# A change to a kernel

A Trainium2 kernel in raw Bass. Each change is traced through the code before it is run; then its result is given, and at the end why.

## The inputs

From the reference program:

~~~python
kernel_name = 'mk_adaln_d2_jaxref_r8_8c1278'
~~~

The reference program's inputs, by name, type and shape:

~~~text
L0_attn_x: float32 [8, 256, 128]
L0_attn_W_dkv: float32 [128, 32]
L0_attn_W_uk: float32 [32, 512]
L0_attn_W_uv: float32 [32, 512]
L0_attn_W_dq: float32 [128, 64]
L0_attn_W_uq: float32 [64, 512]
L0_attn_W_qr: float32 [64, 256]
L0_attn_W_kr: float32 [128, 32]
L0_attn_W_out: float32 [512, 128]
L0_attn_idx_wq: float32 [128, 256]
L0_attn_idx_wk: float32 [128, 64]
L0_attn_idx_w: float32 [4]
L0_attn_raw_delta: float32 [16]
L0_ffn_wqkv: float32 [2, 128, 1536]
L0_ffn_q_scale: float32 [2, 64]
L0_ffn_k_scale: float32 [2, 64]
L0_ffn_wo: float32 [2, 512, 128]
L0_ffn_ln_g: float32 [2, 128]
L0_ffn_ln_b: float32 [2, 128]
L0_ffn_w1: float32 [2, 128, 682]
L0_ffn_b1: float32 [2, 682]
L0_ffn_w2: float32 [2, 341, 128]
L0_ffn_b2: float32 [2, 128]
L0_c: float32 [8, 128]
L0_wmod: float32 [128, 768]
L1_attn_W_qkv: float32 [384, 128]
L1_attn_b_qkv: float32 [384]
L1_attn_W_out: float32 [128, 128]
L1_attn_b_out: float32 [128]
L1_ffn_gate_w: float32 [16, 128]
L1_ffn_expert_bias: float32 [16]
L1_ffn_w_gate: float32 [16, 128, 128]
L1_ffn_w_up: float32 [16, 128, 128]
L1_ffn_w_down: float32 [16, 128, 128]
L1_ffn_shared_gate_w: float32 [128, 128]
L1_ffn_shared_up_w: float32 [128, 128]
L1_ffn_shared_down_w: float32 [128, 128]
L1_c: float32 [8, 128]
L1_wmod: float32 [128, 768]
~~~

## The kernel

This version passes the check below. Parts that the changes do not touch are left out, as marked.

~~~python
import math
from contextlib import ExitStack
import numpy as np
import concourse.bass as bass
from concourse import mybir
F32 = mybir.dt.float32
BF16 = mybir.dt.bfloat16
U32 = mybir.dt.uint32
ALU = mybir.AluOpType
ACT = mybir.ActivationFunctionType
AX = mybir.AxisListType
P = 128
B, L, D = 8, 256, 128
NB = 2
PASSES = B // NB
NT = NB * L // P
W = NB * L
H, DH, DR, DC, DQ = 8, 64, 32, 32, 64
IH = 4
LW, RANKS = 64, 32
GT = L - LW
GP = 4
NG = GT // GP
GF = DC + 2 * DR
WIN = 64
HID = 341
SETUP = ("weights_loaded", "cols_set", "setup_exp", "c_act_ready", "delta_ready", "delta_sin", "mod_mm", "absorb_mm",
         "setup_done", "dve_setup_step", "act_setup_step")
HC = [128, 128, 85]
E1, TOPK = 16, 8
H1, D1 = 16, 8
WMAX = 192
EXCLUDED, FORWARD, TAKEN = -3.0e38, -1.0e30, -3.4e38
MASKED = -1.0e30
SCALE_A = float(DH + DR) ** -0.5
SCALE_1 = 1.0 / math.sqrt(D1)
ROUTE = 2.826
LN_AND_EXP = "natural_log_exp_and_others"
LN_SHIFT = 65536.0
def shape_constants():
# ... lines 41 to 49 left out
    rank = np.arange(LW, LW + RANKS).astype(f)[None, :] * np.tile(theta, 2)[:, None]
# ... lines 51 to 83 left out
    def __init__(self, eng, sem):
        self.eng, self.sem, self.n = eng, sem, 0
    def mark(self, ins):
        ins.then_inc(self.sem, 1)
        self.n += 1
        return self.n
    def wait(self, n=None):
        self.eng.wait_ge(self.sem, self.n if n is None else n)
    def link(self, ins):
        self.mark(ins)
        self.wait()
def program(nc, A, out, idx_scratch, score_scratch):
    ctx = ExitStack()
    with ctx:
        def sb(name, shape, dt=F32):
            return ctx.enter_context(nc.sbuf_tensor(name, shape, dt))
        done = ctx.enter_context(nc.semaphore("pass_done"))
        go = {n: ctx.enter_context(nc.semaphore("go_" + n)) for n in ("sp", "act", "dve", "pe")}
        sems = {}
        def sig(name):
            if name not in sems:
                sems[name] = ctx.enter_context(nc.semaphore(name))
            return sems[name]
        SAf = sb("SAf", [P, 4096])
        loads = []
        def weight(name, shape, src=None):
            t = sb("w_" + name, shape)
            loads.append((t[tuple(slice(None) for _ in shape)], A[name] if src is None else src))
            return t
        ident = weight("ident", [P, P])
# ... lines 114 to 150 left out
        gathT = region[:, parts[0]:parts[1]].rearrange("p (b g c) -> p b g c", b=NB, g=NG)
        pdiag = region[:, parts[1]:parts[2]].rearrange("p (g t h) -> p g t h", g=NG, t=GP)
        gsc = region[:, parts[2]:parts[3]].rearrange("p (i n) -> p i n", i=3)
        xg = region[:, parts[3]:parts[4]].rearrange("p (i n) -> p i n", i=3)
# ... lines 155 to 184 left out
        w_vo = sb("w_vo", [DC, H, D])
        w_vo4 = sb("w_vo4", [P, 2, D])
# ... lines 187 to 192 left out
        mod = sb("mod", [P, 12, NB])
        cqT = sb("cqT", [DQ, W])
        kvsrc = sb("kvsrc", [P, NT, GF])
        ckv_b = sb("ckv_b", [P, NB, DC])
        ckv_c = sb("ckv_c", [LW, NB, DC])
# ... lines 198 to 200 left out
        kaT = sb("kaT", [P, W])
# ... lines 202 to 218 left out
        oTa = kto[:, 3072:4096].rearrange("p (i n) -> p i n", i=2)
# ... lines 220 to 227 left out
        og = wide[0:DC, 0:GT * H].rearrange("p (t h) -> p t h", h=H)
# ... lines 229 to 236 left out
        PT = sb("PT", [P, 4, 512])
# ... lines 238 to 247 left out
        ps = ctx.enter_context(nc.psum_tensor("ps", [P, 8, 512], F32))
        def pass_end(eng, name):
            eng.drain().then_inc(done, 1)
            eng.wait_ge(go[name], 1)
            eng.sem_clear(go[name])
        def cols(k):
            return slice(P * k, P * k + P)
        def bcols(b):
            return slice(L * b, L * b + L)
        def keys(T):
            return P if T == 0 else WMAX
        def key_cols(b, T):
            return slice(L * b, L * b + P) if T == 0 else slice(L * b + LW, L * b + L)
        def SA(T, width):
            return SAf[:, 2048 * T:2048 * T + H * width].rearrange("p (h n) -> p h n", h=H)
        def bc(ap, axis, n):
            v = ap.unsqueeze(axis)
            shape = list(v.shape)
            shape[axis] = n
            return v.broadcast_to(shape)
        q_tmp = [[PT[:, 2 * s + i // 2, 256 * (i % 2):256 * (i % 2) + 256] for i in range(4)] for s in range(2)]
        ls1, rl1 = (t[:, 0:8, :].rearrange("p u h -> p (u h)") for t in (ls, rl))
        def probs1(u):
            return SAf[:, 1024 * (u % 4):1024 * (u % 4) + 1024].rearrange("p (e n) -> p e n", e=4)
        def turned_copy1(eng, u, which, done_):
            z = 2 * u + which
            eng.wait_ge(sig("l1_turned"), z + 1)
            if u >= 2:
                eng.wait_ge(sig("l1_pv"), u - 1)
            if which == 0:
                ins = eng.activation(PT[:, z % 4, :], ps[:, 4 + z % 3, :], ACT.Copy)
            else:
                ins = eng.tensor_copy(PT[:, z % 4, :], ps[:, 4 + z % 3, :])
            ins.then_inc(sig(done_), 1)
        SCORE_BANKS = {0: [(0, (0, 2, 4, 6)), (1, (1, 3, 5, 7))],
                       1: [(0, (0, 2)), (1, (1, 3)), (2, (4, 6)), (3, (5, 7))]}
        SCORE_BANKS_2 = {0: [(0, (0, 1, 2, 3)), (1, (4, 5, 6, 7))],
                         1: [(i, (2 * i, 2 * i + 1)) for i in range(4)]}
        UNITS = {0: [(0, 0), (4, 0)], 1: [(0, 0), (0, 1), (4, 0), (4, 1)]}
        UNITS_BEFORE = [0, 2, 6, 8]
        block = ctx.enter_context(nc.Block())
        @block.sync
        def _(sp):
            for dst, src in loads:
                sp.dma_start(dst, src).then_inc(sig("weights_loaded"), 16)
            for dst, src in rows:
                n = dst.shape[-1] if len(dst.shape) == 2 else dst.shape[1] * dst.shape[2]
                flat = dst[:, :] if len(dst.shape) == 2 else dst[:, :, :].rearrange("p a n -> p (a n)")
                sp.dma_start(flat, src.to_broadcast([P, n])).then_inc(sig("weights_loaded"), 16)
            with sp.Fori(0, PASSES) as it:
                src = A["x"][bass.ds(NB * it, NB), :, :].rearrange("b (t p) d -> p (b t) d", p=P)
                sp.dma_start(x_tok[:, :, :], src).then_inc(sig("x_loaded"), 16)
                for b in range(NB):
                    sp.wait_ge(sig("top_ready"), 2 * b + 2)
                    first = LW * RANKS
                    sp.dma_start(idx_scratch[b, 0:first].rearrange("(p r) -> p r", r=RANKS),
                                 topb[LW:P, 2 * b, :]).then_inc(sig(f"idx_saved{b}"), 16)
                    sp.dma_start(idx_scratch[b, first:].rearrange("(p r) -> p r", r=RANKS),
                                 topb[:, 2 * b + 1, :]).then_inc(sig(f"idx_saved{b}"), 16)
                    sp.wait_ge(sig(f"idx_saved{b}"), 32)
                    sp.dma_start(idxb[b], idx_scratch[b:b + 1, :].to_broadcast([P, GT * RANKS]))\
                      .then_inc(sig(f"idx_spread{b}"), 16)
                for b in range(NB):
                    for n in range(3):
                        sp.wait_ge(sig("gsc_ready"), 3 * b + n + 1)
                        to = score_scratch[b, n, :].rearrange("(m q c) -> q m c", q=4, c=512)
                        sp.dma_start(to, gsc[:, n, :]).then_inc(sig("gsc_saved"), 16)
                    for n in range(3):
                        sp.wait_ge(sig("gsc_saved"), 48 * (b + 1))
                        T, p0 = (0, LW) if n == 0 else (1, LW * (n - 1))
                        if n == 0 and b == 0:
                            sp.wait_ge(sig("hot_ready"), 2 * NB)
                        if n == 0 and b > 0:
                            sp.wait_ge(sig("pt_mm"), 6 * b)
                            sp.wait_ge(sig("xg_loaded"), 192 * b)
                        dst = SA(T, keys(T) + RANKS)
                        for t in range(GP):
                            own = score_scratch[b, n, :].rearrange("(t h g u r) -> t u g h r", t=GP, h=H, g=16, u=GP)
                            sp.dma_start(dst[p0 + t:p0 + LW:GP, :, keys(T):], own[t, t])\
                              .then_inc(sig(f"gsc_back{T}"), 16)
                    for T in range(2):
                        sp.wait_ge(sig("att_prob"), 2 * b + T + 1)
                        for n in ([0] if T == 0 else [1, 2]):
                            p0 = LW if n == 0 else LW * (n - 1)
                            for t in range(GP):
                                sp.dma_start(xg[:, n, RANKS * t:RANKS * t + RANKS],
                                             SA(T, keys(T) + RANKS)[p0 + t:p0 + LW:GP, :, keys(T):])\
                                  .then_inc(sig("xg_loaded"), 16)
                sp.wait_ge(sig("a_out"), 2 * NB)
                for i in range(3):
                    sp.dma_start(experts[:, i, :, :], A["experts"][:, i, :, :]).then_inc(sig("experts_loaded"), 16)
                sp.wait_ge(sig("y_ready"), 1)
                dst = out[bass.ds(NB * it, NB), :, :].rearrange("b (t p) d -> p (b t) d", p=P)
                sp.dma_start(dst, y_tok[:, :, :]).then_inc(sig("y_stored"), 16)
                sp.wait_ge(sig("y_stored"), 16)
                pass_end(sp, "sp")
        @block.vector
        def _(dve):
# ... lines 346 to 401 left out
            with dve.Fori(0, PASSES) as it:
                st = Steps(dve, sig("dve_step"))
                st.link(dve.tensor_copy(mod[:, :, :], modT[:, :, bass.ds(NB * it, NB)]))
                def layernorm(n, src, modulate, nout):
                    dve.wait_ge(sig("ln_mean"), n + 1)
                    dve.tensor_tensor(xc, src, ps[:, 0, :], ALU.subtract).then_inc(sig("ln_centered"), 1)
                    dve.wait_ge(sig("ln_centered"), n + 1)
                    dve.wait_ge(sig("ln_rstd"), n + 1)
                    st.link(dve.tensor_tensor(xc, xc, rstd, ALU.mult))
                    modulate()
                def by_batch(c, s, dst):
                    def go_():
                        for b in range(NB):
                            dve.tensor_scalar(dst[:, bcols(b)], xc[:, bcols(b)], mod[:, c, b:b + 1], mod[:, s, b:b + 1],
                                              ALU.mult, ALU.add).then_inc(sig("ln_out"), 1)
                    return go_
                def tile_max(a, T, width, factor):
                    st.link(dve.tensor_reduce(mx[:, a % 4, :], SA(T, width)[:, :, :], AX.X, ALU.max))
                    if factor is None:
                        ins = dve.tensor_scalar(nb[:, a % 4, :], mx[:, a % 4, :], -SCALE_A, None, ALU.mult)
                    else:
                        ins = dve.scalar_tensor_tensor(nb[:, a % 4, :], mx[:, a % 4, :], -1.0, factor, ALU.mult, ALU.mult)
                    ins.then_inc(sig("att_bias"), 1)
                def tile_scores(a, T, width, mask):
                    dve.wait_ge(sig("att_mm"), a + 1)
                    n, off = keys(T), P * T
                    for bank, heads in (SCORE_BANKS if a < 4 else SCORE_BANKS_2)[T]:
                        k = len(heads)
                        ins = dve.tensor_tensor(
                            SA(T, width)[:, heads[0]:heads[-1] + 1:heads[1] - heads[0], 0:n],
                            ps[:, bank, 0:k * n].rearrange("p (h n) -> p h n", h=k),
                            bc(mask[:, off:off + n], 1, k), ALU.add)
                    ins.then_inc(sig("att_evac"), 1)
                    dve.wait_ge(sig("att_evac"), a + 1)
                def tile_norm(a, T, width):
                    dve.wait_ge(sig("att_exp"), a + 1)
                    st.link(dve.reciprocal(rl[:, a % 4, :], ls[:, a % 4, :]))
                    v = SA(T, width)[:, :, :]
                    dve.tensor_tensor(v, v, bc(rl[:, a % 4, :], 2, width), ALU.mult).then_inc(sig("att_prob"), 1)
                def tile_pt(a, T):
                    for u in range(len(UNITS[T])):
                        if u % 2:
                            dve.wait_ge(sig("pt_mm"), 12 * (a // 4) + UNITS_BEFORE[a % 4] + u + 1)
                            rows_ = P if UNITS[T][u][1] == 0 else LW
                            dve.tensor_copy(PT[0:rows_, u, :], ps[0:rows_, 4 + u % 3, :]).then_inc(sig("pt_dve"), 1)
                dve.wait_ge(sig("xT_copied"), 1)
                layernorm(0, xT[:, :], by_batch(1, 0, hT), 2)
                dve.wait_ge(sig("kr_abs"), 1)
# ... lines 450 to 459 left out
                st.mark(dve.tensor_scalar(kvsrc[:, :, 64:80], kvsrc[:, :, 48:64], -1.0, None, ALU.mult))
                dve.tensor_copy(kvsrc[:, :, 80:96], kvsrc[:, :, 32:48]).then_inc(sig("kvsrc_ready"), 1)
                dve.wait_ge(sig("kvsrc_ready"), 1)
                for b in range(NB):
# ... lines 464 to 488 left out
                for b in range(NB):
# ... lines 490 to 492 left out
                    else:
                        dve.wait_ge(sig("kv_split"), 5)
                    dve.tensor_scalar(hot0[:, :], idxb[b], source[:, 0:1], None, ALU.is_equal).then_inc(sig("hot_ready"), 1)
                    dve.tensor_scalar(hot1[:, :], idxb[b][:, 2 * LW * RANKS:], source[:, 1:2], None, ALU.is_equal)\
                       .then_inc(sig("hot_ready"), 1)
                    dve.wait_ge(sig("hot_ready"), 2 * b + 2)
                    if b > 0:
                        dve.wait_ge(sig("gscore_mm"), 3 * b)
# ... lines 501 to 503 left out
                        dve.tensor_tensor(gath[:, 512 * g:512 * g + 512].rearrange("p (t r) -> p t r", r=RANKS),
                                          ps[0:GF, 2 + g % 2, :].rearrange("p (t r) -> p t r", r=RANKS),
                                          bc(rank_tab[:, :], 1, 16), ALU.mult).then_inc(sig("gath_evac"), 1)
                for b in range(NB):
                    if b > 0:
                        dve.wait_ge(sig("xg_loaded"), 192 * b)
                        dve.wait_ge(sig("pt_mm"), 6 * b)
                        dve.wait_ge(sig("gsc_back0"), 64 * b)
                        dve.wait_ge(sig("gsc_back1"), 128 * b)
                    st.link(dve.memset(SA(0, P + RANKS)[0:LW, :, P:], MASKED))
                    for T in range(2):
                        a = 2 * b + T
                        tile_scores(a, T, keys(T) + RANKS, mask_a)
                        dve.wait_ge(sig(f"gsc_back{T}"), 64 * (1 + T) * (b + 1))
                        tile_max(a, T, keys(T) + RANKS, None)
                    for T in range(2):
                        tile_norm(2 * b + T, T, keys(T) + RANKS)
                    for T in range(2):
                        tile_pt(2 * b + T, T)
                    dve.wait_ge(sig("a_out"), 2 * b + 2)
                    xb = xT[:, bcols(b)]
                    st.link(dve.scalar_tensor_tensor(xb, ps[:, 4, 0:L], mod[:, 2, b:b + 1], xb, ALU.mult, ALU.add))
                    xl = xT[:, L * b + LW:L * b + L]
                    dve.scalar_tensor_tensor(xl, ps[:, 5, 0:GT], mod[:, 2, b:b + 1], xl, ALU.mult, ALU.add)\
                       .then_inc(sig("x_updated"), 1)
                dve.wait_ge(sig("x_updated"), 2)
                layernorm(1, xT[:, :], by_batch(4, 3, fT), 4)
                dve.wait_ge(sig("ln_out"), 4)
                def shift(n):
                    v = fT[:, :].rearrange("p (b t) -> p b t", b=NB)
                    dve.tensor_copy(sh[0:64, :, :], v[0:64, :, :]).then_inc(sig("shifted"), 1)
                    dve.tensor_copy(sh[64:P, :, 1:L], v[64:P, :, 0:L - 1]).then_inc(sig("shifted"), 1)
                    dve.wait_ge(sig("shifted"), 2 * n + 2)
                for l in range(2):
                    shift(2 * l)
                    for k in range(NT):
                        T = k % 2
# ... lines 541 to 582 left out
                    def affine():
                        dve.tensor_scalar(hT[:, :], xc, ln_gb[:, l, 0:1], ln_gb[:, l, 1:2], ALU.mult, ALU.add)\
                           .then_inc(sig("ln_out"), 1)
# ... lines 586 to 621 left out
                    dve.tensor_tensor(xT[:, bcols(b)], xT[:, bcols(b)], xc[:, bcols(b)], ALU.add).then_inc(sig("x_updated"), 1)
# ... lines 623 to 660 left out
        def _(act):
# ... lines 662 to 672 left out
            with act.Fori(0, PASSES) as it:
                st = Steps(act, sig("act_step"))
                act.preload_act_table_set(LN_AND_EXP)
                act.wait_ge(sig("x_turned"), 1)
                act.activation(xT[:, :], ps[:, 0, :], ACT.Copy).then_inc(sig("xT_copied"), 1)
                def layernorm(n):
                    act.wait_ge(sig("ln_centered"), n + 1)
                    act.activation(sq, xc, ACT.Square).then_inc(sig("ln_squared"), 1)
                    act.wait_ge(sig("ln_var"), n + 1)
                    st.link(act.activation(rstd, ps[:, 1, :], ACT.Ln, bias=eps_col[:, :]))
                    act.activation(rstd, rstd, ACT.Exp, scale=-0.5).then_inc(sig("ln_rstd"), 1)
                def tile_exp(a, T, width, scale):
                    act.wait_ge(sig("att_bias"), a + 1)
                    for h in range(H):
                        v = SA(T, width)[:, h, :]
                        ins = act.activation(v, v, ACT.Exp, bias=nb[:, a % 4, h:h + 1],
                                             scale=SCALE_A if scale is None else scale[:, h:h + 1],
                                             accum_out=ls[:, a % 4, h:h + 1])
                    ins.then_inc(sig("att_exp"), 1)
                def tile_pt(a, T):
                    for u in range(0, len(UNITS[T]), 2):
                        act.wait_ge(sig("pt_mm"), 12 * (a // 4) + UNITS_BEFORE[a % 4] + u + 1)
                        act.activation(PT[:, u, :], ps[:, 4 + u % 3, :], ACT.Copy).then_inc(sig("pt_act"), 1)
                def tile_out(a, dst):
                    act.wait_ge(sig("att_pv"), a + 1)
                    n = dst.shape[1]
                    act.activation(dst[:, :, cols(a % 4)], ps[:, 7, 0:n * P].rearrange("p (i n) -> p i n", i=n), ACT.Copy)\
                       .then_inc(sig("o_copied"), 1)
                layernorm(0)
                for i, (dst, bank) in enumerate(((kiT, 3), (qiT[:, 0, :], 4), (qiT[:, 1, :], 5))):
                    act.wait_ge(sig("a_proj"), i + 1)
                    act.activation(dst, ps[:, bank, :], ACT.Copy).then_inc(sig("a_copied"), 1)
                act.wait_ge(sig("a_proj"), 4)
                act.activation(cqT[:, :], ps[0:DQ, 2, :], ACT.Copy).then_inc(sig("a_copied"), 1)
                act.wait_ge(sig("kv_proj"), 1)
                kvp = ps[:, 6, 0:NT * (DC + DR)].rearrange("p (k n) -> p k n", k=NT)
# ... lines 709 to 719 left out
                act.wait_ge(sig("kaT_turned"), 1)
                act.activation(kaT[:, :], ps[:, 7, :], ACT.Copy).then_inc(sig("ka_copied"), 1)
                def query_parts(k):
                    q_abs, q_mu = q_tmp[k % 2][0:2]
# ... lines 724 to 732 left out
                    lat = ps[:, k % 2, 0:256].rearrange("p (h n) -> p h n", h=H)
                    act.activation(qa[k % 2][:, :, 0:DC], lat, ACT.Copy).then_inc(sig("q_latent"), 1)
                    act.activation(qb[k % 2][:, :, 0:DC], lat, ACT.Copy).then_inc(sig("q_latent"), 1)
                query_parts(0)
                for k in range(NT):
# ... lines 738 to 743 left out
                    for i in range(2):
                        src = ps[0:GF, 3 + i, :].rearrange("p (h t) -> p t h", h=4)[:, p0:P, :]
                        act.activation(qbT[:, k // 2, t0:t1, 4 * i:4 * i + 4], src, ACT.Copy).then_inc(sig("qb_copied"), 1)
                for b in range(NB):
                    if b > 0:
                        act.wait_ge(sig("gsc_saved"), 48 * b)
                    for n in range(3):
                        act.wait_ge(sig("gathT_mm"), 3 * b + n + 1)
                        act.activation(gathT[:, b, 16 * n:16 * n + 16, :],
                                       ps[:, (3 * b + n) % 2, :].rearrange("p (j c) -> p j c", c=DC), ACT.Copy)\
                           .then_inc(sig("gathT_ready"), 1)
                        act.wait_ge(sig("gscore_mm"), 3 * b + n + 1)
                        act.activation(gsc[:, n, :], ps[:, 5 + n, :], ACT.Copy).then_inc(sig("gsc_ready"), 1)
                for b in range(NB):
                    for T in range(2):
                        tile_exp(2 * b + T, T, keys(T) + RANKS, None)
                    for T in range(2):
                        tile_pt(2 * b + T, T)
                        tile_out(2 * b + T, oTa)
                    act.wait_ge(sig("xg_turned"), b + 1)
                    act.wait_ge(sig("pdiag_zero"), 1)
                    for t in range(GP):
                        part = slice(RANKS * t, RANKS * t + RANKS)
                        act.activation(pdiag[part, :, t, :], ps[part, 0, 0:3 * P].rearrange("p (j h) -> p j h", h=H),
                                       ACT.Copy).then_inc(sig("pdiag_ready"), 1)
                    for n in range(3):
                        act.wait_ge(sig("og_mm"), 3 * b + n + 1)
                        act.activation(og[:, 64 * n:64 * n + 64, :],
                                       ps[0:DC, 1 + n, :].rearrange("p (t h) -> p t h", h=H), ACT.Copy)\
                           .then_inc(sig("og_ready"), 1)
                layernorm(1)
                for l in range(2):
                    def values(b, c):
                        act.wait_ge(sig("v_mm"), 6 * l + 3 * b + c + 1)
                        r = LW if c == 2 else P
                        act.activation(vt[0:r, b, c, :], ps[0:r, 4 + c % 2, :], ACT.Copy).then_inc(sig("v_copied"), 1)
                    def squares(k):
                        m = NT * l + k
                        act.wait_ge(sig("qk_mm"), m + 1)
                        if k >= 2:
                            act.wait_ge(sig("ssq_ready"), m - 1)
                        act.activation(SAf[:, 1024 * (k % 2):1024 * (k % 2) + 1024]
                                       .rearrange("p (s n) -> p s n", s=2),
                                       ps[:, 2 * (k % 2):2 * (k % 2) + 2, :], ACT.Square).then_inc(sig("qk_squared"), 1)
                    squares(0)
                    for k in range(NT):
# ... lines 790 to 802 left out
                        qt = ps[:, 6, :].rearrange("p (i n) -> p i n", i=4)
                        act.activation(q_half[0:DH, :, 0, cols(k)], qt[0:DH], ACT.Copy).then_inc(sig("q_copied"), 1)
                        act.activation(q_half[DH:P, :, 1, cols(k)], qt[DH:P], ACT.Copy).then_inc(sig("q_copied"), 1)
                        act.activation(kT[:, :, cols(k)], ps[:, 7, :].rearrange("p (i n) -> p i n", i=4), ACT.Copy)\
# ... lines 807 to 864 left out
        def _(pe):
# ... lines 866 to 886 left out
            with pe.Fori(0, PASSES) as it:
# ... lines 888 to 891 left out
                def layernorm(n, src):
                    mm(ps[:, 0, :], mean_mat[:, :], src, start=True, stop=True).then_inc(sig("ln_mean"), 1)
                    pe.wait_ge(sig("ln_squared"), n + 1)
                    mm(ps[:, 1, :], mean_mat[:, :], sq, start=True, stop=True).then_inc(sig("ln_var"), 1)
                def tile_scores(a, T, kk):
                    b, k = (a % 4) // 2, a % 4
                    n = keys(T)
                    for bank, heads in SCORE_BANKS[T]:
                        for j, h in enumerate(heads):
                            r = slice(DH * (h % 2), DH * (h % 2) + DH)
                            last = mm(ps[:, bank, n * j:n * j + n], qaT[r, h // 2, cols(k)], kk(r, h, key_cols(b, T)),
                                      start=True, stop=True)
                    last.then_inc(sig("att_mm"), 1)
                def tile_pt(a, T, width):
                    for u, (h0, c) in enumerate(UNITS[T]):
                        first, n = (0, P) if c == 0 else (P, LW)
                        if u == 3:
                            pe.wait_ge(sig("pt_act"), pt_act(a) + 1)
                        for i in range(4):
                            last = pe.transpose(ps[0:n, 4 + u % 3, P * i:P * i + P],
                                                SA(T, width)[:, h0 + i, first:first + n], ident[:, :])
                        last.then_inc(sig("pt_mm"), 1)
                def pt_act(a):
                    return 6 * (a // 4) + UNITS_BEFORE[a % 4] // 2
                def tile_pv(a, T, m, lhs):
                    per = P // m
                    chunks = 1 + T
                    if a > 0:
                        pe.wait_ge(sig("o_copied"), a)
                    for h in range(H):
                        for c in range(chunks):
                            u = (h // 4) * chunks + c
                            who = "pt_act" if u % 2 == 0 else "pt_dve"
                            if h % 4 == 0:
                                pe.wait_ge(sig(who), pt_act(a) + u // 2 + 1)
                            n = P if c == 0 else LW
                            q = m * (h % per)
                            last = mm(ps[q:q + m, 7, P * (h // per):P * (h // per) + P], lhs(h, c),
                                      PT[0:n, u, P * (h % 4):P * (h % 4) + P], start=(c == 0), stop=(c == chunks - 1))
                    last.then_inc(sig("att_pv"), 1)
                pe.wait_ge(sig("xT_copied"), 1)
                layernorm(0, xT[:, :])
# ... lines 934 to 962 left out
                def queries_raw(k):
                    if k >= 2:
                        pe.wait_ge(sig("q2_log"), 2 * k - 2)
                        pe.wait_ge(sig("q_latent"), 2 * k - 2)
                    mm(ps[:, k % 2, 0:H * DC], cqT[:, cols(k)], w_q2[:, 0:H * DC], start=True, stop=True)
                    mm(ps[:, 5 + k % 2, 0:H * DR], cqT[:, cols(k)], w_q2[:, H * DC:], start=True, stop=True)\
                      .then_inc(sig("q2_mm"), 1)
# ... lines 970 to 1015 left out
                        last.then_inc(sig("gathT_mm"), 1)
                pe.wait_ge(sig("gathT_ready"), 6)
                pe.wait_ge(sig("ka_copied"), 1)
                for b in range(NB):
                    for T in range(2):
                        a = 2 * b + T
                        if a > 0:
                            pe.wait_ge(sig("att_evac"), a)
                        if b > 0:
                            pe.wait_ge(sig("pdiag_ready"), 4 * b)
                            pe.wait_ge(sig("og_ready"), 3 * b)
                            pe.wait_ge(sig("x_updated"), b)
                        tile_scores(a, T, lambda r, h, c: kaT[r, c])
                    for T in range(2):
                        a = 2 * b + T
                        pe.wait_ge(sig("att_prob"), a + 1)
                        if a > 0:
                            pe.wait_ge(sig("att_pv"), a)
                        tile_pt(a, T, keys(T) + RANKS)
                        lat = {(0, 0): kvsrc[:, 2 * b, 0:DC], (1, 0): ckv_b[:, b, :], (1, 1): ckv_c[:, b, :]}
                        tile_pv(a, T, DC, lambda h, c: lat[T, c])
                    pe.wait_ge(sig("xg_loaded"), 192 * (b + 1))
                    pe.wait_ge(sig("att_evac"), 2 * b + 2)
                    for n in range(3):
                        last = pe.transpose(ps[:, 0, P * n:P * n + P], xg[:, n, :], ident[:, :])
                    last.then_inc(sig("xg_turned"), 1)
                    pe.wait_ge(sig("pdiag_ready"), 4 * b + 4)
                    for n in range(3):
                        for j in range(16 * n, 16 * n + 16):
                            c0 = RANKS * (j - 16 * n)
                            last = mm(ps[0:DC, 1 + n, c0:c0 + GP * H], gathT[:, b, j, :],
                                      pdiag[:, j, :, :].rearrange("p t h -> p (t h)"), start=True, stop=True)
                        last.then_inc(sig("og_mm"), 1)
                    pe.wait_ge(sig("o_copied"), 2 * b + 2)
                    pe.wait_ge(sig("og_ready"), 3 * b + 3)
                    for i in range(2):
                        last = mm(ps[:, 4, 0:L], w_vo4[:, i, :], oTa[:, i, bcols(b)], start=(i == 0), stop=(i == 1))
                    last.then_inc(sig("a_out"), 1)
                    for h in range(H):
                        last = mm(ps[:, 5, 0:GT], w_vo[:, h, :], og[:, :, h], start=(h == 0), stop=(h == H - 1))
                    last.then_inc(sig("a_out"), 1)
                pe.wait_ge(sig("x_updated"), 2)
                layernorm(1, xT[:, :])
                for l in range(2):
                    pe.wait_ge(sig("shifted"), 4 * l + 2)
                    def values(b, c):
                        n = 6 * l + 3 * b + c
                        if n > 0:
                            pe.wait_ge(sig("v_copied"), n)
                        first, m = ((0, P), (LW, P), (L - LW, LW))[c]
                        mm(ps[0:m, 4 + c % 2, :], sh[:, b, first:first + m], wqkv[:, l, 1024:], start=True, stop=True)\
                          .then_inc(sig("v_mm"), 1)
                    def queries_keys(k):
                        m = NT * l + k
                        if k >= 2:
                            pe.wait_ge(sig("qk_ready"), m - 1)
                            pe.wait_ge(sig("qk_squared"), m - 1)
                        x = sh[:, k // 2, P * (k % 2):P * (k % 2) + P]
                        bank = 2 * (k % 2)
                        mm(ps[:, bank, :], x, wqkv[:, l, 0:512], start=True, stop=True)
                        mm(ps[:, bank + 1, :], x, wqkv[:, l, 512:1024], start=True, stop=True).then_inc(sig("qk_mm"), 1)
# ... lines 1077 to 1097 left out
                    def scores0(a, T):
                        k, n = a % 4, keys(T)
                        for h in range(H):
                            bank, j = (h // 4, h % 4) if T == 0 else (h // 2, h % 2)
                            last = mm(ps[:, bank, n * j:n * j + n], q_half[:, h // 2, h % 2, cols(k)],
                                      kT[:, h // 2, key_cols(k // 2, T)], start=True, stop=True)
                        last.then_inc(sig("att_mm"), 1)
                    def values0(a, T):
                        b = (a % 4) // 2
                        tile_pv(a, T, DH, lambda h, c: vt[0:(P if c == 0 else LW), b, T + c, DH * h:DH * h + DH])
# ... lines 1108 to 1146 left out
                def scores1(u):
                    k = u // 4
                    pe.wait_ge(sig("q_own"), u + 1)
                    if u >= 2:
                        pe.wait_ge(sig("l1_exp"), u - 1)
                    for e in range(4):
                        last = mm(ps[:, 2 * (u % 2) + e // 2, L * (e % 2):L * (e % 2) + L], q_own[:, u % 4, e, :],
                                  k1T[:, bcols(k // 2)], start=True, stop=True)
                    last.then_inc(sig("l1_mm"), 1)
                def turn1(u):
                    pe.wait_ge(sig("l1_exp"), u + 1)
                    for z in (2 * u, 2 * u + 1):
                        if z >= 3:
                            pe.wait_ge(sig("l1_pt_act" if (z - 3) % 2 == 0 else "l1_pt_dve"), (z - 3) // 2 + 1)
                        for i in range(4):
                            e, c = 2 * (z % 2) + i // 2, i % 2
                            last = pe.transpose(ps[:, 4 + z % 3, P * i:P * i + P], probs1(u)[:, e, P * c:P * c + P], ident[:, :])
                        last.then_inc(sig("l1_turned"), 1)
                def values1(u):
                    k, g = u // 4, u % 4
                    pe.wait_ge(sig("l1_pt_act"), u + 1)
                    pe.wait_ge(sig("l1_pt_dve"), u + 1)
                    for e in range(4):
                        for c in range(2):
                            z, i = 2 * u + e // 2, 2 * (e % 2) + c
                            last = mm(ps[32 * g:32 * g + 32, 7, cols(k)], v_own[:, 2 * (k // 2) + c, g, e, :],
                                      PT[:, z % 4, P * i:P * i + P], start=(e == 0 and c == 0), stop=(e == 3 and c == 1))
                    last.then_inc(sig("l1_pv"), 1)
# ... lines 1175 to 1197 left out
                def expert_in(e):
                    s = e % 2
                    if e >= 2:
                        pe.wait_ge(sig("e_silu"), e - 1)
                    mm(ps[:, s, :], experts[:, 0, e, :], hT[:, :], start=True, stop=True).then_inc(sig("e_gate"), 1)
                    if e >= 2:
                        pe.wait_ge(sig("e_hidden"), e - 1)
                    mm(ps[:, 2 + s, :], experts[:, 1, e, :], hT[:, :], start=True, stop=True).then_inc(sig("e_up"), 1)
                def expert_weight(e):
                    if e < E1:
                        mm(ps[:, 4 + e % 2, :], bc(ident[0:E1, e], 1, P), combT[:, :], start=True, stop=True)\
                          .then_inc(sig("e_comb"), 1)
# ... lines 1210 to 1232 left out
        def _(pool):
            pool.wait_ge(sig("setup_done"), 1)
            with pool.Fori(0, PASSES) as it:
# ... lines 1236 to 1250 left out
                for k in range(NT):
                    T = k % 2
# ... lines 1253 to 1286 left out
def lay_out(a):
# ... lines 1288 to 1304 left out
    o["delta_col"] = np.tile(n["L0_attn_raw_delta"], GF // (DR // 2)).reshape(GF, 1)
# ... lines 1306 to 1334 left out
def kernel(**inputs):
# ... lines 1336 to 1339 left out
    A = {k: nc.dram_tensor("in_" + k, v.shape, mybir.dt.from_np(v.dtype), kind="ExternalInput").ap()
         for k, v in arrays.items()}
    out = nc.dram_tensor("out_x", (B, L, D), F32, kind="ExternalOutput").ap()
    idx = nc.dram_tensor("idx_scratch", (NB, GT * RANKS), BF16, kind="Internal").ap()
    scores = nc.dram_tensor("score_scratch", (NB, 3, P * 512), F32, kind="Internal").ap()
# ... lines 1345 to 1348 left out
~~~

## The check

Each version is built for the chip and then run in the instruction-level simulator with its race detector on. The run must end, and the outputs must be finite and agree with the reference within bounds. A version can fail by a data race, a semaphore race, a deadlock, NaN or inf, wrong values, a read of memory that it has not written, or a refusal by the build. The simulator fills memory that was never written with NaN and refuses most reads of bytes that still belong to an earlier tile. The race detector takes semaphore waits and drains, with what follows from them, as order. Queue order serves between TensorE's matmuls and transposes, except in the row-tile case below; on another engine it does not order a compute instruction's write after an earlier compute instruction's read, whatever the distance. It also counts as data races, when nothing orders them, two engines on one PSUM bank and 32-partition quadrant, reads included; two matmuls from different row tiles of one tiling mode into one bank and quadrant; and two Pool instructions in which different Q7 cores both read or both write the same 16 partitions, the cores being counted from each operand's start partition. A wait on an engine's compute instruction covers its earlier compute instructions. Most reads of SBUF or PSUM bytes last written under another tensor's name are refused, padding included.

## Change 1, to the kernel above

~~~diff
--- before.py
+++ after.py
@@ -307,32 +307,44 @@
                     sp.wait_ge(sig(f"idx_saved{b}"), 32)
                     sp.dma_start(idxb[b], idx_scratch[b:b + 1, :].to_broadcast([P, GT * RANKS]))\
                       .then_inc(sig(f"idx_spread{b}"), 16)
-                for b in range(NB):
+                def save_scores(b):
                     for n in range(3):
                         sp.wait_ge(sig("gsc_ready"), 3 * b + n + 1)
                         to = score_scratch[b, n, :].rearrange("(m q c) -> q m c", q=4, c=512)
                         sp.dma_start(to, gsc[:, n, :]).then_inc(sig("gsc_saved"), 16)
-                    for n in range(3):
-                        sp.wait_ge(sig("gsc_saved"), 48 * (b + 1))
-                        T, p0 = (0, LW) if n == 0 else (1, LW * (n - 1))
-                        if n == 0 and b == 0:
-                            sp.wait_ge(sig("hot_ready"), 2 * NB)
-                        if n == 0 and b > 0:
-                            sp.wait_ge(sig("pt_mm"), 6 * b)
-                            sp.wait_ge(sig("xg_loaded"), 192 * b)
-                        dst = SA(T, keys(T) + RANKS)
+                def scores_back(b, T):
+                    sp.wait_ge(sig("gsc_saved"), 48 * (b + 1))
+                    if b == 0:
+                        sp.wait_ge(sig("hot_ready"), 2 * NB)
+                    else:
+                        sp.wait_ge(sig("pt_mm"), 6 * (b - 1) + UNITS_BEFORE[1 + T])
+                        sp.wait_ge(sig(f"xg_loaded{T}"), 64 * (1 + T) * b)
+                    for n in ([0] if T == 0 else [1, 2]):
+                        p0 = LW if n == 0 else LW * (n - 1)
                         for t in range(GP):
                             own = score_scratch[b, n, :].rearrange("(t h g u r) -> t u g h r", t=GP, h=H, g=16, u=GP)
-                            sp.dma_start(dst[p0 + t:p0 + LW:GP, :, keys(T):], own[t, t])\
+                            sp.dma_start(SA(T, keys(T) + RANKS)[p0 + t:p0 + LW:GP, :, keys(T):], own[t, t])\
                               .then_inc(sig(f"gsc_back{T}"), 16)
+                def probs_out(b, T):
+                    sp.wait_ge(sig("att_prob"), 2 * b + T + 1)
+                    if b > 0:
+                        sp.wait_ge(sig("xg_turned"), b)
+                    for n in ([0] if T == 0 else [1, 2]):
+                        p0 = LW if n == 0 else LW * (n - 1)
+                        for t in range(GP):
+                            sp.dma_start(xg[:, n, RANKS * t:RANKS * t + RANKS],
+                                         SA(T, keys(T) + RANKS)[p0 + t:p0 + LW:GP, :, keys(T):])\
+                              .then_inc(sig(f"xg_loaded{T}"), 16)
+                save_scores(0)
+                scores_back(0, 0)
+                scores_back(0, 1)
+                for b in range(1, NB):
+                    save_scores(b)
                     for T in range(2):
-                        sp.wait_ge(sig("att_prob"), 2 * b + T + 1)
-                        for n in ([0] if T == 0 else [1, 2]):
-                            p0 = LW if n == 0 else LW * (n - 1)
-                            for t in range(GP):
-                                sp.dma_start(xg[:, n, RANKS * t:RANKS * t + RANKS],
-                                             SA(T, keys(T) + RANKS)[p0 + t:p0 + LW:GP, :, keys(T):])\
-                                  .then_inc(sig("xg_loaded"), 16)
+                        probs_out(b - 1, T)
+                        scores_back(b, T)
+                for T in range(2):
+                    probs_out(NB - 1, T)
                 sp.wait_ge(sig("a_out"), 2 * NB)
                 for i in range(3):
                     sp.dma_start(experts[:, i, :, :], A["experts"][:, i, :, :]).then_inc(sig("experts_loaded"), 16)
@@ -443,7 +455,7 @@
                         if u % 2:
                             dve.wait_ge(sig("pt_mm"), 12 * (a // 4) + UNITS_BEFORE[a % 4] + u + 1)
                             rows_ = P if UNITS[T][u][1] == 0 else LW
-                            dve.tensor_copy(PT[0:rows_, u, :], ps[0:rows_, 4 + u % 3, :]).then_inc(sig("pt_dve"), 1)
+                            dve.tensor_copy(PT[0:rows_, u, :], ps[0:rows_, 4 + u % (2 if a < 4 else 3), :]).then_inc(sig("pt_dve"), 1)
                 dve.wait_ge(sig("xT_copied"), 1)
                 layernorm(0, xT[:, :], by_batch(1, 0, hT), 2)
                 dve.wait_ge(sig("kr_abs"), 1)
@@ -504,27 +516,28 @@
                         dve.tensor_tensor(gath[:, 512 * g:512 * g + 512].rearrange("p (t r) -> p t r", r=RANKS),
                                           ps[0:GF, 2 + g % 2, :].rearrange("p (t r) -> p t r", r=RANKS),
                                           bc(rank_tab[:, :], 1, 16), ALU.mult).then_inc(sig("gath_evac"), 1)
-                for b in range(NB):
-                    if b > 0:
-                        dve.wait_ge(sig("xg_loaded"), 192 * b)
-                        dve.wait_ge(sig("pt_mm"), 6 * b)
-                        dve.wait_ge(sig("gsc_back0"), 64 * b)
-                        dve.wait_ge(sig("gsc_back1"), 128 * b)
-                    st.link(dve.memset(SA(0, P + RANKS)[0:LW, :, P:], MASKED))
-                    for T in range(2):
-                        a = 2 * b + T
+                for a in range(2 * NB + 2):
+                    b, T = a // 2, a % 2
+                    if a < 2 * NB:
+                        if b > 0:
+                            dve.wait_ge(sig(f"xg_loaded{T}"), 64 * (1 + T) * b)
+                            dve.wait_ge(sig("pt_mm"), 6 * (b - 1) + UNITS_BEFORE[1 + T])
+                        if T == 0:
+                            st.link(dve.memset(SA(0, P + RANKS)[0:LW, :, P:], MASKED))
                         tile_scores(a, T, keys(T) + RANKS, mask_a)
+                    if a >= 2:
+                        tile_pt(a - 2, T)
+                    if a < 2 * NB:
                         dve.wait_ge(sig(f"gsc_back{T}"), 64 * (1 + T) * (b + 1))
                         tile_max(a, T, keys(T) + RANKS, None)
-                    for T in range(2):
-                        tile_norm(2 * b + T, T, keys(T) + RANKS)
-                    for T in range(2):
-                        tile_pt(2 * b + T, T)
+                    if 0 < a <= 2 * NB:
+                        tile_norm(a - 1, 1 - T, keys(1 - T) + RANKS)
+                for b in range(NB):
                     dve.wait_ge(sig("a_out"), 2 * b + 2)
                     xb = xT[:, bcols(b)]
-                    st.link(dve.scalar_tensor_tensor(xb, ps[:, 4, 0:L], mod[:, 2, b:b + 1], xb, ALU.mult, ALU.add))
+                    st.link(dve.scalar_tensor_tensor(xb, ps[:, 6, 0:L], mod[:, 2, b:b + 1], xb, ALU.mult, ALU.add))
                     xl = xT[:, L * b + LW:L * b + L]
-                    dve.scalar_tensor_tensor(xl, ps[:, 5, 0:GT], mod[:, 2, b:b + 1], xl, ALU.mult, ALU.add)\
+                    dve.scalar_tensor_tensor(xl, ps[:, 6, L:L + GT], mod[:, 2, b:b + 1], xl, ALU.mult, ALU.add)\
                        .then_inc(sig("x_updated"), 1)
                 dve.wait_ge(sig("x_updated"), 2)
                 layernorm(1, xT[:, :], by_batch(4, 3, fT), 4)
@@ -692,7 +705,8 @@
                 def tile_pt(a, T):
                     for u in range(0, len(UNITS[T]), 2):
                         act.wait_ge(sig("pt_mm"), 12 * (a // 4) + UNITS_BEFORE[a % 4] + u + 1)
-                        act.activation(PT[:, u, :], ps[:, 4 + u % 3, :], ACT.Copy).then_inc(sig("pt_act"), 1)
+                        act.activation(PT[:, u, :], ps[:, 4 + u % (2 if a < 4 else 3), :], ACT.Copy)\
+                           .then_inc(sig("pt_act"), 1)
                 def tile_out(a, dst):
                     act.wait_ge(sig("att_pv"), a + 1)
                     n = dst.shape[1]
@@ -754,23 +768,30 @@
                            .then_inc(sig("gathT_ready"), 1)
                         act.wait_ge(sig("gscore_mm"), 3 * b + n + 1)
                         act.activation(gsc[:, n, :], ps[:, 5 + n, :], ACT.Copy).then_inc(sig("gsc_ready"), 1)
-                for b in range(NB):
-                    for T in range(2):
-                        tile_exp(2 * b + T, T, keys(T) + RANKS, None)
-                    for T in range(2):
-                        tile_pt(2 * b + T, T)
-                        tile_out(2 * b + T, oTa)
+                def gathered(b):
                     act.wait_ge(sig("xg_turned"), b + 1)
                     act.wait_ge(sig("pdiag_zero"), 1)
                     for t in range(GP):
                         part = slice(RANKS * t, RANKS * t + RANKS)
-                        act.activation(pdiag[part, :, t, :], ps[part, 0, 0:3 * P].rearrange("p (j h) -> p j h", h=H),
+                        act.activation(pdiag[part, :, t, :], ps[part, 2, 0:3 * P].rearrange("p (j h) -> p j h", h=H),
                                        ACT.Copy).then_inc(sig("pdiag_ready"), 1)
+                    if b > 0:
+                        act.wait_ge(sig("a_out"), 2 * b)
                     for n in range(3):
                         act.wait_ge(sig("og_mm"), 3 * b + n + 1)
                         act.activation(og[:, 64 * n:64 * n + 64, :],
-                                       ps[0:DC, 1 + n, :].rearrange("p (t h) -> p t h", h=H), ACT.Copy)\
+                                       ps[0:DC, 3 - n % 2, :].rearrange("p (t h) -> p t h", h=H), ACT.Copy)\
                            .then_inc(sig("og_ready"), 1)
+                for a in range(2 * NB + 2):
+                    T = a % 2
+                    if a < 2 * NB:
+                        tile_exp(a, T, keys(T) + RANKS, None)
+                    if a >= 2:
+                        tile_out(a - 2, oTa)
+                    if 0 < a <= 2 * NB:
+                        tile_pt(a - 1, 1 - T)
+                    if a >= 3 and T == 1:
+                        gathered((a - 3) // 2)
                 layernorm(1)
                 for l in range(2):
                     def values(b, c):
@@ -905,10 +926,10 @@
                 def tile_pt(a, T, width):
                     for u, (h0, c) in enumerate(UNITS[T]):
                         first, n = (0, P) if c == 0 else (P, LW)
-                        if u == 3:
-                            pe.wait_ge(sig("pt_act"), pt_act(a) + 1)
+                        if u == 3 or (u == 2 and a < 4):
+                            pe.wait_ge(sig("pt_dve" if u == 3 and a < 4 else "pt_act"), pt_act(a) + 1)
                         for i in range(4):
-                            last = pe.transpose(ps[0:n, 4 + u % 3, P * i:P * i + P],
+                            last = pe.transpose(ps[0:n, 4 + u % (2 if a < 4 else 3), P * i:P * i + P],
                                                 SA(T, width)[:, h0 + i, first:first + n], ident[:, :])
                         last.then_inc(sig("pt_mm"), 1)
                 def pt_act(a):
@@ -1016,44 +1037,52 @@
                         last.then_inc(sig("gathT_mm"), 1)
                 pe.wait_ge(sig("gathT_ready"), 6)
                 pe.wait_ge(sig("ka_copied"), 1)
-                for b in range(NB):
+                def gathered(b):
                     for T in range(2):
-                        a = 2 * b + T
-                        if a > 0:
-                            pe.wait_ge(sig("att_evac"), a)
-                        if b > 0:
-                            pe.wait_ge(sig("pdiag_ready"), 4 * b)
-                            pe.wait_ge(sig("og_ready"), 3 * b)
-                            pe.wait_ge(sig("x_updated"), b)
-                        tile_scores(a, T, lambda r, h, c: kaT[r, c])
-                    for T in range(2):
-                        a = 2 * b + T
-                        pe.wait_ge(sig("att_prob"), a + 1)
-                        if a > 0:
-                            pe.wait_ge(sig("att_pv"), a)
-                        tile_pt(a, T, keys(T) + RANKS)
-                        lat = {(0, 0): kvsrc[:, 2 * b, 0:DC], (1, 0): ckv_b[:, b, :], (1, 1): ckv_c[:, b, :]}
-                        tile_pv(a, T, DC, lambda h, c: lat[T, c])
-                    pe.wait_ge(sig("xg_loaded"), 192 * (b + 1))
-                    pe.wait_ge(sig("att_evac"), 2 * b + 2)
+                        pe.wait_ge(sig(f"xg_loaded{T}"), 64 * (1 + T) * (b + 1))
+                    pe.wait_ge(sig("att_evac"), min(2 * b + 4, 2 * NB))
+                    if b > 0:
+                        pe.wait_ge(sig("og_ready"), 3 * b)
                     for n in range(3):
-                        last = pe.transpose(ps[:, 0, P * n:P * n + P], xg[:, n, :], ident[:, :])
+                        last = pe.transpose(ps[:, 2, P * n:P * n + P], xg[:, n, :], ident[:, :])
                     last.then_inc(sig("xg_turned"), 1)
                     pe.wait_ge(sig("pdiag_ready"), 4 * b + 4)
                     for n in range(3):
+                        if n == 2:
+                            pe.wait_ge(sig("og_ready"), 3 * b + 1)
                         for j in range(16 * n, 16 * n + 16):
                             c0 = RANKS * (j - 16 * n)
-                            last = mm(ps[0:DC, 1 + n, c0:c0 + GP * H], gathT[:, b, j, :],
+                            last = mm(ps[0:DC, 3 - n % 2, c0:c0 + GP * H], gathT[:, b, j, :],
                                       pdiag[:, j, :, :].rearrange("p t h -> p (t h)"), start=True, stop=True)
                         last.then_inc(sig("og_mm"), 1)
                     pe.wait_ge(sig("o_copied"), 2 * b + 2)
                     pe.wait_ge(sig("og_ready"), 3 * b + 3)
+                    if b > 0:
+                        pe.wait_ge(sig("x_updated"), b)
                     for i in range(2):
-                        last = mm(ps[:, 4, 0:L], w_vo4[:, i, :], oTa[:, i, bcols(b)], start=(i == 0), stop=(i == 1))
+                        last = mm(ps[:, 6, 0:L], w_vo4[:, i, :], oTa[:, i, bcols(b)], start=(i == 0), stop=(i == 1))
                     last.then_inc(sig("a_out"), 1)
                     for h in range(H):
-                        last = mm(ps[:, 5, 0:GT], w_vo[:, h, :], og[:, :, h], start=(h == 0), stop=(h == H - 1))
+                        last = mm(ps[:, 6, L:L + GT], w_vo[:, h, :], og[:, :, h], start=(h == 0), stop=(h == H - 1))
                     last.then_inc(sig("a_out"), 1)
+                for a in range(2 * NB + 2):
+                    T = a % 2
+                    if a < 2 * NB:
+                        if a > 0:
+                            pe.wait_ge(sig("att_evac"), a)
+                        tile_scores(a, T, lambda r, h, c: kaT[r, c])
+                    if a >= 2:
+                        b = (a - 2) // 2
+                        lat = {(0, 0): kvsrc[:, 2 * b, 0:DC], (1, 0): ckv_b[:, b, :], (1, 1): ckv_c[:, b, :]}
+                        tile_pv(a - 2, T, DC, lambda h, c: lat[T, c])
+                    if 0 < a <= 2 * NB:
+                        pe.wait_ge(sig("att_prob"), a)
+                        if a > 1:
+                            pe.wait_ge(sig("pt_act"), pt_act(a - 1))
+                            pe.wait_ge(sig("pt_dve"), pt_act(a - 1))
+                        tile_pt(a - 1, 1 - T, keys(1 - T) + RANKS)
+                    if a >= 3 and T == 1:
+                        gathered((a - 3) // 2)
                 pe.wait_ge(sig("x_updated"), 2)
                 layernorm(1, xT[:, :])
                 for l in range(2):
~~~

### Trace

1. Hunks in order.
   - sync: the per-b loop becomes save_scores, scores_back and probs_out. `xg_loaded` splits into `xg_loaded0` and `xg_loaded1`. Touches gsc, score_scratch, SA(0), SA(1), xg, and waits on pt_mm, att_prob and xg_turned.
   - vector tile_pt: PSUM source bank becomes 4 + u % 2 for a < 4.
   - vector attention: a software pipeline over a = 0..5, and the x update reads bank 6 instead of banks 4 and 5.
   - scalar tile_pt: same bank change.
   - scalar attention: the same pipeline, with gathered(b) reading banks 2, 3, 2, 3.
   - tensor tile_pt: banks 4 and 5, with waits before u = 2 and u = 3.
   - tensor attention: the pipeline, with gathered(b) on banks 2, 3 and 6.

2. Sync counts. probs_out(b, 0) issues 4 DMAs, so `xg_loaded0` gains 64. probs_out(b, 1) issues 8, so `xg_loaded1` gains 128. The waits `64 * (1 + T) * b` and `64 * (1 + T) * (b + 1)` match. gsc_back0 gains 64 per batch and gsc_back1 gains 128, as DVE expects. Each wait takes a full total, which is what the Trainium skill's page "DMA: Bandwidth & Descriptors" demands of a completion semaphore.

3. Can second-batch increments meet a first-batch wait? scores_back(1, 0) sits behind probs_out(0, 0), which waits for att_prob 1. DVE produces that after its waits for gsc_back0 at 64 and gsc_back1 at 128. probs_out(1, T) waits for `xg_turned` 1, which PE signals after its own xg_loaded waits, and for att_prob 3, which DVE gives after its waits. These counts keep apart.

4. SA bytes in the overlap. scores_back(1, 0) writes partitions 64..127, columns 128..159 of each head in SA(0). tile_scores(2) writes columns 0..127 and the memset writes partitions 0..63, so they are disjoint. The old probabilities in the written columns were read by probs_out(0, 0), covered by xg_loaded0 at 64. The transposes read columns 0..127 only, and DVE waits for pt_mm 2 before tile_scores(2) overwrites those. SA(0) needs 1280 columns of 2048 and SA(1) needs 1792.

5. First trips by hand.
   - a = 0: PE does scores(0). DVE does memset, evac 0 and max 0. ACT does exp 0.
   - a = 1: PE waits for att_evac 1, does scores(1), waits for att_prob 1, then tile_pt(0). DVE does evac 1, max 1 and norm 0, giving att_prob 1. ACT does exp 1, then tile_pt(0), giving pt_act 1.
   - PE tile_pt(0) has units 0 and 1 only, banks 4 and 5, with no inner wait. pt_mm reaches 2.

6. Trip a = 2.
   - DVE waits for xg_loaded0 ≥ 64 and pt_mm ≥ 6*0 + UNITS_BEFORE[1] = 2, both reached. It does memset, evac 2 (PE's scores(2) follows att_evac 2), and tile_pt(0), giving pt_dve 1. It waits for gsc_back0 128, does max 2, then norm 1, giving att_prob 2.
   - PE does scores(2), then tile_pv(0) with pt_act 1 and pt_dve 1. It waits for att_prob 2 and for pt_act and pt_dve ≥ pt_act(1) = 2 // 2 = 1, then enters tile_pt(1).
   - ACT does exp 2, tile_out(0), then enters tile_pt(1).

7. PE inside tile_pt(1), `UNITS[1]` having four units. u = 0 writes bank 4 (pt_mm 3) and u = 1 writes bank 5 (pt_mm 4). At u = 2 it waits for `pt_act` ≥ 1 + 1 = 2. ACT's copy of unit 0 waits for pt_mm ≥ 0 + UNITS_BEFORE[1] + 0 + 1 = 3, reached, so it gives pt_act 2. Unit 2 goes to bank 4 and pt_mm is 5. At u = 3 the wait is `sig("pt_dve" if u == 3 and a < 4 else "pt_act")` at pt_act(1) + 1 = 2. Who brings pt_dve from 1 to 2?

8. It is DVE's tile_pt(1) at u = 1, `dve.tensor_copy(PT[0:rows_, u, :], ...)`. In DVE's loop `tile_pt(a - 2, T)` handles tile 1 at a = 3. Before it in that trip come, with b = 1 and T = 1:
   `dve.wait_ge(sig(f"xg_loaded{T}"), 64 * (1 + T) * b)` at 128, and
   `dve.wait_ge(sig("pt_mm"), 6 * (b - 1) + UNITS_BEFORE[1 + T])`, that is 0 + UNITS_BEFORE[2] = 6.
   pt_mm stands at 5. The sixth increment is PE's `last.then_inc(sig("pt_mm"), 1)` for u = 3 of tile 1, which stands behind the pt_dve wait.

9. Could another increment break the cycle? The printed increments of pt_mm are in PE's tile_pt, and PE is stopped there. pt_dve is printed only in DVE's tile_pt; DVE's trip a = 2 made one copy, since UNITS[0] has a single odd unit. The same base of zero is used by tile_pv's own wait, pt_dve ≥ pt_act(0) + 0 + 1 = 1, so no earlier unseen phase is counted in. DVE runs its waits in program order and cannot reach the copy first. So PE waits for pt_dve 2 and DVE for pt_mm 6, for ever.

10. Does the old order matter? Before, DVE ran `tile_pt(2 * b + T, T)` in its own batch, for batch 0 with no pt_mm 6 in front, and PE's u = 3 waited for pt_act because bank 4 was reused there. Folding to two banks makes u = 3 reuse bank 5, which DVE drains. That creates the dependence on a DVE copy now placed behind the overwrite guard of SA(1).

11. Others stall with them. Sync's scores_back(1, 1) also waits for pt_mm 6. ACT reaches exp 3 and waits for att_bias 4, which DVE gives in trip a = 3. Nothing there frees either party.

12. Races before the stop. Scores(2) in banks 0 and 1 follows att_evac 2. Unit 0 of tile 1 rewrites bank 4 after pt_act 1, and unit 1 rewrites bank 5 after pt_dve 1. ACT rewrites PT slot 0 after pt_mm 3, behind tile_pv(0) on PE. The DVE memset of SA(0) follows pt_mm 2, itself behind att_prob 1, so norm 0 has finished. No conflict appears.

13. Later places, never reached. gathered(0) uses banks 2 and 3 after att_evac 4, and n = 2 reuses bank 3 - 0 = 3 after og_ready 1. Bank 6 holds 256 + 192 = 448 columns, within 512. Its second group starts after the first is complete, so clearing bits harms nothing.

14. Left out: the pass-end clearing of semaphores and any unseen use of `xg_loaded`. Neither affects the cycle in pass 0. The forecast is a hang in the first pass at tile 1, unit 3, certain on every schedule, ahead of any other fault.

Verdict before the run: it deadlocks (chance of passing: 2 in 100).

### Result

The version deadlocked.

~~~text
DeadlockException: Deadlock detected!
simulate(): machine quiescent with 65 timeline(s) still parked — deadlock:
  core 0 I-1453: parked on SemWait { wait: SyncWait { sync_type: semaphore, id: 153, ant_name: Some("att_bias"), wait_mode: sem_ge_imm, wait_value: Some(4), wait_reg: None }, receive_overhead_ns: 8 }
  core 0 I-169: parked on SemWait { wait: SyncWait { sync_type: semaphore, id: 119, ant_name: Some("pt_mm"), wait_mode: sem_ge_imm, wait_value: Some(6), wait_reg: None }, receive_overhead_ns: 0 }
  core 0 I-2545: parked on SemWait { wait: SyncWait { sync_type: semaphore, id: 155, ant_name: Some("pt_dve"), wait_mode: sem_ge_imm, wait_value: Some(2), wait_reg: None }, receive_overhead_ns: 29 }
[cut]
~~~

## Trying a fix

Steps 7 and 8 found this. The message's `pt_dve` 2 is the tensor engine's wait before unit 3, its `pt_mm` 6 the vector engine's guard before `tile_scores(3)`, and its `att_bias` 4 is step 11's scalar wait. The other parked timelines are cut. The copies must precede that guard.

~~~diff
--- before.py
+++ after.py
@@ -519,4 +519,6 @@
                 for a in range(2 * NB + 2):
                     b, T = a // 2, a % 2
+                    if a >= 2:
+                        tile_pt(a - 2, T)
                     if a < 2 * NB:
                         if b > 0:
@@ -526,6 +528,4 @@
                             st.link(dve.memset(SA(0, P + RANKS)[0:LW, :, P:], MASKED))
                         tile_scores(a, T, keys(T) + RANKS, mask_a)
-                    if a >= 2:
-                        tile_pt(a - 2, T)
                     if a < 2 * NB:
                         dve.wait_ge(sig(f"gsc_back{T}"), 64 * (1 + T) * (b + 1))
~~~

At a = 3 the copy of unit 1 needs only `pt_mm` 4 and gives `pt_dve` 2. Unit 3 then brings `pt_mm` to 6, its copy brings `pt_dve` to 3, and `tile_scores(3)` may start. Counts and guards stay as they were, and the later trips close by hand. The remaining risk is a fault the deadlock hid: bank 6 shared by both output groups, or a left-out user of `xg_loaded` or of aliased memory. Chance of passing: 84 in 100.

The patched version passed the check.

The run confirms that moving DVE's copies ahead of the guard is enough to break the cycle; the patched version was not run on a chip. It cures the fault, and gives up evacuating the scores of tile a before the copies of tile a - 2. "The copies must precede that guard" is too strong: unit 1's copy suffices, or unit 3 in bank 4 behind `pt_act`. The `pt_mm` 6 line names no engine and may be Sync's `scores_back(1, 1)`.

## Why change 1 failed

The rule comes from the code: each engine runs its own stream in order, so two engines whose waits need each other's later instructions never move. In the earlier kernel unit 3 reused bank 4 and waited for ScalarE's copy, and DVE's `tile_pt` for batch 0 came before its wait for `pt_mm` at 6. A chip would hang too (not run).

The trace in hindsight. The forecast of a hang was right. Steps 7 and 8 decided it and hold, and step 11 named the scalar engine's wait, which the message shows. The message bears out step 9's reading that no other increment freed either wait, since `pt_dve` 2 and `pt_mm` 6 were never reached; in the passing version only the place of DVE's copies changed. The failing run stopped before the places of step 13; the patched version keeps banks 2, 3 and 6 as step 13 describes them, and passed. The waits and increments of the cycle are all printed; only the absence of a further increment, in step 9, leaned on left-out lines.

To carry over. When a software-pipelined loop moves one engine's copies behind an overwrite guard, and fewer PSUM banks make the producer wait for those copies inside a tile, compare the guard's count with the count the producer has reached at that inner wait.
